# A change to a kernel

A Trainium2 kernel in raw Bass. Each change is traced through the code before it is run; then its result is given, and at the end why.

## The inputs

From the reference program:

~~~python
kernel_name = 'mk_conv_seq_d1_conv_nhwc96_fe286c'
_drawn_inputs = setup_inputs
def setup_inputs(seed: int = 0):
    np.random.seed(seed)
    _w = jnp.asarray
    def _rec_inputs():
        import jax
        import jax.numpy as jnp
        _gk = jax.random.key(seed)
        x = -9.26e-05 + 0.9999 * jax.random.normal(jax.random.fold_in(_gk, 1), (8, 512, 96, 96), jnp.float32)
        return x
    x = _rec_inputs()
    def _L0_conv_setup():
        import jax, jax.numpy as jnp
        import numpy as np
        B, C, H, W = (8, 512, 96, 96)
        CQ = C // 8
        NEG = jnp.float32(1e+30)
        ks = jax.random.split(jax.random.key(seed), 8)
        s = 0.05
        return {'x': jax.random.normal(ks[0], (B, C, H, W), jnp.float32), 'Wq': jax.random.normal(ks[1], (CQ, C), jnp.float32) * s, 'bq': jnp.zeros((CQ,), jnp.float32), 'Wk': jax.random.normal(ks[2], (CQ, C), jnp.float32) * s, 'bk': jnp.zeros((CQ,), jnp.float32), 'Wv': jax.random.normal(ks[3], (C, C), jnp.float32) * s, 'bv': jnp.zeros((C,), jnp.float32), 'gamma': jnp.full((1,), 0.1, jnp.float32)}
    _L0_conv_all = _L0_conv_setup()
    _L0_conv_in = {k: v for k, v in _L0_conv_all.items() if k in ('Wq', 'bq', 'Wk', 'bk', 'Wv', 'bv', 'gamma', )}
    del _L0_conv_all
    return {
        "x": x,
        "L0_conv_Wq": _L0_conv_in["Wq"],
        "L0_conv_bq": _L0_conv_in["bq"],
        "L0_conv_Wk": _L0_conv_in["Wk"],
        "L0_conv_bk": _L0_conv_in["bk"],
        "L0_conv_Wv": _L0_conv_in["Wv"],
        "L0_conv_bv": _L0_conv_in["bv"],
        "L0_conv_gamma": _L0_conv_in["gamma"],
    }
def setup_inputs(seed=0):
    import zlib
    import numpy as np
    out = dict(_drawn_inputs(seed))
    spreads = {'L0_conv_bq': (0.0, 0.321), 'L0_conv_bk': (0.0, 0.8), 'L0_conv_bv': (0.0, 0.8)}
    factors = {}
    for name, (base, spread) in spreads.items():
        noise = np.random.default_rng([zlib.crc32(name.encode()), seed]).standard_normal(out[name].shape)
        drawn = base * np.exp(spread * noise) if base else spread * noise
        out[name] = jnp.asarray(drawn.astype(out[name].dtype))
    for name, factor in factors.items():
        out[name] = (out[name] * factor).astype(out[name].dtype)
    return out
~~~

## The kernel

This version passes the check below. Parts that the changes do not touch are left out, as marked.

~~~python
from contextlib import ExitStack
import concourse.bass as bass
from concourse import mybir
# ... lines 4 to 9 stand in the diff
N = 96
POS = N * N
ROWS = 4
CP = ROWS * N
CHUNKS = N // ROWS
ERING = 4
PRING = 3
PIECE = 2
PIECES = N // PIECE
# ... lines 19 to 25 stand in the diff
def a_chunks(n):
    return [2 * (n - A_FIRST), 2 * (n - A_FIRST) + 1] if A_FIRST <= n <= A_LAST else []
def b_groups(n):
# ... lines 29 to 32 left out
def criss_cross_attention(nc, x, x_col, x_row, wqk_t, wv_t, bqk, bv, gamma, out):
    B = x.shape[0]
    C = wv_t.shape[0]
    CT = C // P
    CQ = wqk_t.shape[1] // 2
    assert x.shape[1] == CHUNKS and x.shape[2] == P and x.shape[3] == CT * CP and 2 * CQ == P
# ... lines 39 to 45 stand in the diff
            return (at or ctx).enter_context(nc.sbuf_tensor(name, shape, dt))
        def sem(name):
            return ctx.enter_context(nc.semaphore(name))
# ... lines 49 to 58 stand in the diff
            Sx_first = sb("Sx_first", [P, 2, CT, CP], F32R, s2)
            raw_v = sb("raw_v", [P, CT, C], F32, s2)
            raw_qk = sb("raw_qk", [P, CT, P], F32, s2)
        Y = sb("Y", [P, CHUNKS + 1, CT, CP])
        SX_SLOTS, E_SLOT, KQ_SLOT, KG_SLOT = (2, 3), 4, 5, 11
        Wv_hi = sb("Wv_hi", [P, CT, C], F32R)
        Wv_lo = sb("Wv_lo", [P, CT, C], F32R)
        Wqk_hi = sb("Wqk_hi", [P, CT, P], F32R)
        Wqk_lo = sb("Wqk_lo", [P, CT, P], F32R)
        XT_r = sb("XT_r", [P, RRING, PIECE, C])
# ... lines 69 to 88 stand in the diff
            return Sx_first if a == 0 and m % 2 else Sx
        def qk_ps(a, m):
            return bank[3] if a == 0 and m % 2 else bank[5]
        def er_ps(a, m):
# ... lines 93 to 98 stand in the diff
        wqk_in, wv_in, small_in = sem("wqk_in"), sem("wv_in"), sem("small_in")
        w_hi_made, w_lo_made, gbv_made = sem("w_hi_made"), sem("w_lo_made"), sem("gbv_made")
        ident_made, zeros_made = sem("ident_made"), sem("zeros_made")
        xt_zeroed, kg_zeroed = sem("xt_zeroed"), sem("kg_zeroed")
        xa_in = [sem(f"xa_in{j}") for j in range(2)]
        xa_first_in = [sem(f"xa_first_in{j}") for j in range(4)]
        x_hi_made, x_lo_made, x_half_used = sem("x_hi_made"), sem("x_lo_made"), sem("x_half_used")
        qk_summed, kq_evicted = sem("qk_summed"), sem("kq_evicted")
        q_gathered, k_gathered = sem("q_gathered"), sem("k_gathered")
        e_summed, e_maxed, e_shifted = sem("e_summed"), sem("e_maxed"), sem("e_shifted")
# ... lines 109 to 117 stand in the diff
        c_moved_dve, c_moved_act, r_added = sem("c_moved_dve"), sem("c_moved_act"), sem("r_added")
        y_hi_made, y_lo_made = sem("y_hi_made"), sem("y_lo_made")
        proj_summed, out_made = sem("proj_summed"), sem("out_made")
# ... lines 121 to 129 stand in the diff
            return n + START[s]
        def e_no(a, i):
            return a * (2 * CHUNKS) + i + 1
        def p_no(b, i):
            return b * (2 * CHUNKS) + i + 1
        def o_no(b, i):
            return b * (2 * N) + i + 1
        def out_landed(eng, b, n):
            eng.wait_ge(out_stored[n % 2], past(out_stored[n % 2], 16 * (b * (CHUNKS // 2) + n // 2 + 1)))
        def e_landed(eng, a, i):
            eng.wait_ge(e_stored[i % ERING], past(e_stored[i % ERING], 16 * (a * (2 * CHUNKS // ERING) + i // ERING + 1)))
# ... lines 141 to 147 left out
        def _(sp):
            for s in by_dma:
                sp.sem_inc(s, START[s])
            def load_xa(a, m):
                if m >= 2:
                    sp.wait_ge(x_lo_made, past(x_lo_made, (a * CHUNKS + m - 1) * HALVES))
                else:
                    out_landed(sp, a - 1, m)
                sp.dma_start(XA[:, m % 2, :, :].rearrange("p t n -> p (t n)"), x[a, m, :, :]).then_inc(xa_in[m % 2], 16)
            def load_xa_first(m):
                if m >= 4:
                    sp.wait_ge(x_lo_made, past(x_lo_made, (m - 3) * HALVES))
# ... lines 160 to 176 stand in the diff
                    sp.wait_ge(o_summed, past(o_summed, o_no(b, -1)))
                elif i < CRING:
                    sp.wait_ge(proj_summed, past(proj_summed, b * (CHUNKS * CT)))
                else:
                    sp.wait_ge(o_summed, past(o_summed, o_no(b, (i - CRING) * PIECE + PIECE - 1)))
                sp.dma_start(column_piece(i)[0:N, :, :], x_col[b, :, i * PIECE:(i + 1) * PIECE, :])\
                    .then_inc(xtc_in[i % CRING], 16)
            def load_xtr(b, i):
                if i < RRING:
                    sp.wait_ge(o_summed, past(o_summed, o_no(b, (PIECES - CRING + i) * PIECE + PIECE - 1)))
                else:
                    sp.wait_ge(o_summed, past(o_summed, o_no(b, N + (i - RRING) * PIECE + PIECE - 1)))
                sp.dma_start(XT_r[0:N, i % RRING, :, :], x_row[b, :, i * PIECE:(i + 1) * PIECE, :])\
                    .then_inc(xtr_in[i % RRING], 16)
            def load_xres(b, n):
                if n in (0, CHUNKS - 1):
                    sp.wait_ge(x_lo_made, past(x_lo_made, min(b + (1 if n == 0 else 2), B) * CHUNKS * HALVES))
                    out_landed(sp, b - 1 if n == 0 else b, CHUNKS - 1 if n == 0 else 0)
                else:
                    sp.wait_ge(y_lo_made, past(y_lo_made, (b * CHUNKS + n) * HALVES))
                sp.dma_start(Y[:, out_slot(n), :, :].rearrange("p t n -> p (t n)"), x[b, n, :, :])\
                    .then_inc(xres_in[n % 2], 16)
            def store_out(b, n):
                sp.wait_ge(out_made, past(out_made, (b * CHUNKS + n + 1) * CT))
# ... lines 201 to 220 left out
            def row_stage(b, more):
# ... lines 222 to 226 left out
                for n in range(CHUNKS):
                    a_now = a_chunks(n) if more else []
                    b_now = b_groups(n) if more else []
# ... lines 230 to 281 left out
            def last(b):
# ... lines 283 to 285 left out
            for j in range(2):
                sp.wait_ge(out_stored[j], past(out_stored[j], 16 * (CHUNKS // 2) * B))
        @block.gpsimd
        def _(pool):
            for s in by_pool:
                pool.sem_inc(s, START[s])
            def gather_k(a, g):
                if g == 0:
                    pool.wait_ge(kq_evicted, past(kq_evicted, (a + 1) * CHUNKS))
                    pool.wait_ge(kg_zeroed, a + 1)
                pool.wait_ge(e_summed, past(e_summed, e_no(a, CHUNKS + g - 2)))
# ... lines 297 to 299 left out
            def zero_kg(a, before=True):
                if before:
                    out_landed(pool, a - 1, KG_SLOT)
                    pool.wait_ge(p_scaled, past(p_scaled, p_no(a - 1, CHUNKS + B_FIRST + 3)))
                nc.gpsimd.memset(Kg[CQ:P, :, :], 0.0).then_inc(kg_zeroed, 1)
# ... lines 305 to 321 stand in the diff
            def column_stage(b):
                for i in range(PRING):
                    scale(b, i)
                zero_xt(b)
                for g in range(CHUNKS):
                    scale(b, g + PRING)
            def row_stage(b, more):
                scale(b, CHUNKS + 3)
                for n in range(CHUNKS):
                    b_now = b_groups(n) if more else []
# ... lines 332 to 345 left out
            def prologue():
                nc.gpsimd.memset(ident[:, :], 0.0).then_inc(ident_made, 1)
                pool.wait_ge(ident_made, 1)
                nc.gpsimd.affine_select(out=ident[:, :], in_=ident[:, :], compare_op=ALU.not_equal, fill=1.0,
                                        base=0, pattern=[[-1, N]], channel_multiplier=1).then_inc(ident_made, 1)
# ... lines 351 to 366 left out
            def last(b):
# ... lines 368 to 371 left out
        def _(act):
            for s in by_act:
                act.sem_inc(s, START[s])
            def round_x(a, m):
# ... lines 376 to 382 left out
                for h, cts in enumerate(halves):
                    if h == 0:
                        act.wait_ge(x_half_used, past(x_half_used, a * CHUNKS + m + 1 - turns(a)))
                    else:
                        act.wait_ge(qk_summed, past(qk_summed, a * CHUNKS + m + 1 - turns(a)))
                    nc.scalar.activation(sx(a, m)[:, 0, cts, :], xa(a, m)[:, cts, :], ACT.Copy).then_inc(x_hi_made, 1)
            def evict_kq(a, m, before=True):
                ps = qk_ps(a, m)
                act.wait_ge(qk_summed, past(qk_summed, a * CHUNKS + m + 1))
                act.wait_ge(e_summed, past(e_summed, e_no(a, m - 2)))
                if m % 4 == 0 and before:
                    out_landed(act, a - 1, KQ_SLOT + m // 4)
                nc.scalar.activation(KQ[:, m * CP:(m + 1) * CP], ps[:, 0:CP], ACT.Identity, bias=bqk_sb[:, :])
                nc.scalar.activation(Q[0:CQ, m % 2, :], ps[CQ:P, 0:CP], ACT.Identity, bias=bqk_sb[CQ:P, :])\
# ... lines 397 to 403 stand in the diff
                    act.wait_ge(kq_evicted, past(kq_evicted, (a + 1) * CHUNKS))
                act.wait_ge(e_summed, past(e_summed, e_no(a, CHUNKS + g - 2)))
# ... lines 406 to 423 stand in the diff
                if n == 0:
# ... lines 425 to 435 stand in the diff
                for i in range(ERING):
# ... lines 437 to 449 stand in the diff
                    if a_now:
                        evict_kq(b + 1, a_now[0])
                        round_x(b + 1, a_now[1])
                        exponentials(b + 1, a_now[0])
                        evict_kq(b + 1, a_now[1])
                    if more and n + 1 == A_FIRST:
# ... lines 456 to 458 left out
                    if b_now and b_now[0] == 0:
                        gather_q(b + 1, 0)
                        gather_q(b + 1, 1)
                    for g in b_now[:3]:
                        if g + 2 < CHUNKS:
                            gather_q(b + 1, g + 2)
# ... lines 465 to 472 stand in the diff
                        if g + 2 < CHUNKS:
# ... lines 474 to 479 stand in the diff
                nc.scalar.activation(Wqk_hi[:, :, :], raw_qk[:, :, :], ACT.Copy).then_inc(w_hi_made, 1)
                round_x(0, 0)
                round_x(0, 1)
                act.wait_ge(small_in, 48)
                for m in range(CHUNKS):
                    evict_kq(0, m, before=False)
# ... lines 486 to 491 left out
                gather_q(0, 1)
                for g in range(CHUNKS):
# ... lines 494 to 499 stand in the diff
                row_stage(b, True)
            def last(b):
                column_stage(b)
                row_stage(b, False)
            batches(act, prologue, whole, last)
        @block.vector
        def _(dve):
            for s in by_dve:
                dve.sem_inc(s, START[s])
            def low_x(a, m):
                for h, cts in enumerate(halves):
                    dve.wait_ge(x_hi_made, past(x_hi_made, (a * CHUNKS + m) * HALVES + h + 1))
                    nc.vector.tensor_tensor(sx(a, m)[:, 1, cts, :], xa(a, m)[:, cts, :],
                                            sx(a, m)[:, 0, cts, :].bitcast(F32), ALU.subtract).then_inc(x_lo_made, 1)
            def low_y(b, n, h):
                dve.wait_ge(y_hi_made, past(y_hi_made, (b * CHUNKS + n) * HALVES + h + 1))
                nc.vector.tensor_tensor(Sy[:, 1, halves[h], :], Y[:, n + 1, halves[h], :],
                                        Sy[:, 0, halves[h], :].bitcast(F32), ALU.subtract).then_inc(y_lo_made, 1)
            def shift(a, i, before=True):
# ... lines 519 to 532 stand in the diff
                if along:
# ... lines 534 to 578 stand in the diff
                at = Y[:, n + 1, :, r * N:(r + 1) * N]
                nc.vector.tensor_tensor(at, or_ps[i % RBANKS][:, 0:CT * N].rearrange("p (t n) -> p t n", t=CT), at,
                                        ALU.add).then_inc(r_added, 1)
            def finish(b, n, c):
                dve.wait_ge(proj_summed, past(proj_summed, (b * CHUNKS + n) * CT + c + 1))
                if c == 0:
                    j = n % 2
                    dve.wait_ge(xres_in[j], past(xres_in[j], 16 * (b * (CHUNKS // 2) + n // 2 + 1)))
                at = Y[:, out_slot(n), c, :]
# ... lines 588 to 604 stand in the diff
                low_y(b, 0, 1)
                add_row(b, 1, 2)
                add_row(b, 1, 3)
                for n in range(CHUNKS):
# ... lines 609 to 614 stand in the diff
                    if b_now and b_now[0]:
                        sum_z(b + 1, CHUNKS + b_now[0] - 1)
                    if a_now:
                        low_x(b + 1, a_now[1])
                        shift(b + 1, a_now[0])
                    if b_now:
# ... lines 621 to 635 stand in the diff
                            low_x(b + 1, a_now[1] + 1)
                        shift(b + 1, a_now[1])
                    if b_now:
# ... lines 639 to 645 stand in the diff
                    if n + 2 < CHUNKS:
                        add_row(b, n + 2, 0)
                    if n + 1 < CHUNKS:
# ... lines 649 to 655 stand in the diff
                        add_row(b, n + 2, 2)
                        add_row(b, n + 2, 3)
                    if a_now:
                        sum_z(b + 1, a_now[1])
                    for g in b_now[4:]:
                        shift(b + 1, CHUNKS + g)
                        sum_z(b + 1, CHUNKS + g - 1)
            def prologue():
                dve.wait_ge(w_hi_made, 1)
                nc.vector.tensor_tensor(Wqk_lo[:, :, :], raw_qk[:, :, :], Wqk_hi[:, :, :].bitcast(F32),
                                        ALU.subtract).then_inc(w_lo_made, 1)
# ... lines 667 to 678 left out
                nc.vector.tensor_tensor(Wv_lo[:, :, :], raw_v[:, :, :], Wv_hi[:, :, :].bitcast(F32), ALU.subtract)\
                    .then_inc(w_lo_made, 1)
                dve.wait_ge(small_in, 48)
                nc.vector.tensor_scalar(bv_sb[:, :], bv_sb[:, :], gamma_sb[:, 0:1], None, ALU.mult)\
# ... lines 683 to 695 stand in the diff
            def last(b):
                column_stage(b)
                row_stage(b, False)
            batches(dve, prologue, whole, last)
        @block.tensor
        def _(pe):
            for s in by_pe:
                pe.sem_inc(s, START[s])
            def project_kq(a, m):
                ps = qk_ps(a, m)
                pe.wait_ge(kq_evicted, past(kq_evicted, a * CHUNKS + m + 1 - turns(a)))
                if m == 0:
                    pe.wait_ge(f_made, past(f_made, a * 2))
                for ct in range(CT):
                    if ct % (CT // HALVES) == 0:
                        pe.wait_ge(x_lo_made, past(x_lo_made, (a * CHUNKS + m) * HALVES + ct // (CT // HALVES) + 1))
                    for n, (w, lo) in enumerate(((Wqk_hi, 0), (Wqk_hi, 1), (Wqk_lo, 0))):
                        last = nc.tensor.matmul(ps[:, 0:CP], w[:, ct, :], sx(a, m)[:, lo, ct, :],
                                                start=(ct == 0 and n == 0), stop=(ct == CT - 1 and n == 2))
                    if ct == CT // HALVES - 1:
                        last.then_inc(x_half_used, 1)
                last.then_inc(qk_summed, 1)
            def row_energies(a, m):
                pe.wait_ge(kq_evicted, past(kq_evicted, a * CHUNKS + m + 1))
                pe.wait_ge(e_shifted, past(e_shifted, e_no(a, m - turns(a))))
                for r in range(ROWS):
                    last = nc.tensor.matmul(er_ps(a, m)[0:N, r * N:(r + 1) * N], Q[:, m % 2, r * N:(r + 1) * N],
                                            KQ[:, m * CP + r * N:m * CP + (r + 1) * N], start=True, stop=True)
                last.then_inc(e_summed, 1)
            def column_energies(a, g):
                pe.wait_ge(q_gathered, past(q_gathered, a * CHUNKS + g + 1))
                pe.wait_ge(k_gathered, past(k_gathered, a * CHUNKS + g + 1))
                pe.wait_ge(e_shifted, past(e_shifted, e_no(a, CHUNKS + g - 2)))
                for r in range(ROWS):
                    last = nc.tensor.matmul(ec_ps[g % 2][0:N, r * N:(r + 1) * N], Q[:, g % 2, r * N:(r + 1) * N],
                                            Kg[:, g % 2, r * N:(r + 1) * N], start=True, stop=True)
# ... lines 732 to 754 stand in the diff
                moved = c_moved_act if r % 2 else c_moved_dve
                pe.wait_ge(moved, past(moved, b * (N // 2) + (i - CBANKS) // 2 + 1))
                for ct in range(CT):
                    last = nc.tensor.matmul(oc_ps[i % CBANKS][:, ct * N:(ct + 1) * N],
                                            column_piece(j)[:, u, ct * P:(ct + 1) * P], Pt[:, g % 2, r * N:(r + 1) * N],
                                            start=True, stop=True)
                last.then_inc(o_summed, 1)
            def attend_row(b, n, r):
# ... lines 763 to 775 stand in the diff
                    last = nc.tensor.matmul(or_ps[i % RBANKS][:, ct * N:(ct + 1) * N],
                                            XT_r[:, j % RRING, u, ct * P:(ct + 1) * P],
                                            Pt[:, n % 2, r * N:(r + 1) * N], start=True, stop=True)
                last.then_inc(o_summed, 1)
            def project(b, n, c):
                pe.wait_ge(out_made, past(out_made, (b * CHUNKS + n) * CT + c - 1))
                at = slice(c * P, (c + 1) * P)
                for ct in range(CT):
                    if c == 0 and ct % (CT // HALVES) == 0:
                        pe.wait_ge(y_lo_made, past(y_lo_made, (b * CHUNKS + n) * HALVES + ct // (CT // HALVES) + 1))
                    for k, (w, lo) in enumerate(((Wv_hi, 0), (Wv_hi, 1), (Wv_lo, 0))):
                        last = nc.tensor.matmul(proj_ps[c % 2][:, 0:CP], w[:, ct, at], Sy[:, lo, ct, :],
# ... lines 788 to 805 stand in the diff
                    a_now = a_chunks(n) if more else []
                    b_now = b_groups(n) if more else []
                    turn_now = more and n == CHUNKS - 1
                    if a_now:
                        project_kq(b + 1, a_now[0])
                    project(b, n, 0)
                    if a_now:
# ... lines 813 to 819 stand in the diff
                        project_kq(b + 1, a_now[1])
                    if b_now:
                        column_energies(b + 1, b_now[1])
                    project(b, n, 2)
                    if a_now:
                        row_energies(b + 1, a_now[1])
# ... lines 826 to 835 stand in the diff
                    if b_now:
                        column_energies(b + 1, b_now[3])
# ... lines 838 to 842 left out
            def prologue():
# ... lines 844 to 850 left out
                for g in range(CHUNKS):
                    column_energies(0, g)
# ... lines 853 to 859 stand in the diff
            def last(b):
                column_stage(b)
                row_stage(b, False)
            batches(pe, prologue, whole, last)
def kernel(**inputs):
# ... lines 865 to 869 left out
    B, C, H, W = x.shape
# ... lines 871 to 888 left out
~~~

## The check

Each version is built for the chip and then run in the instruction-level simulator with its race detector on. The run must end, and the outputs must be finite and agree with the reference within bounds. A version can fail by a data race, a semaphore race, a deadlock, NaN or inf, wrong values, a read of memory that it has not written, or a refusal by the build. The simulator fills memory that was never written with NaN and refuses most reads of bytes that still belong to an earlier tile.

## Change 1, to the kernel above

~~~diff
--- before.py
+++ after.py
@@ -4,6 +4,7 @@
 ALU = mybir.AluOpType
 ACT = mybir.ActivationFunctionType
 AX_X = mybir.AxisListType.X
+AX_XY = mybir.AxisListType.XY
 F32 = mybir.dt.float32
 F32R = mybir.dt.float32r
 P = 128
@@ -19,7 +20,9 @@
 CRING = 6
 RRING = 3
 CBANKS = 4
-RBANKS = 3
+RBANKS = 4
+BLOCK = 32
+BLOCKS = N // BLOCK
 A_FIRST, A_LAST = 6, 17
 B_FIRST, B_LAST = 18, 22
 B_EACH = 5
@@ -39,7 +42,7 @@
     HALVES = 2
     halves = [slice(h * CT // HALVES, (h + 1) * CT // HALVES) for h in range(HALVES)]
     SLOT = CT * CP
-    e_dram = nc.dram_tensor("e_scratch", (2, B, N, N, N), F32, kind="Internal").ap()
+    e_dram = nc.dram_tensor("e_scratch", (2, B, CHUNKS, BLOCKS, N, ROWS * BLOCK), F32, kind="Internal").ap()
     ctx = ExitStack()
     with ctx:
         def sb(name, shape, dt=F32, at=None):
@@ -49,10 +52,12 @@
         with ExitStack() as s1:
             XA = sb("XA", [P, 2, CT, CP], F32, s1)
             Sx = sb("Sx", [P, 2, CT, CP], F32R, s1)
-            E = sb("E", [P, ERING, ROWS, N], F32, s1)
+            E = sb("E", [P, ERING, CP], F32, s1)
             KQ = sb("KQ", [P, POS], F32, s1)
             Kg = sb("Kg", [P, 2, CP], F32, s1)
             st = sb("st", [P, 4, N], F32, s1)
+            mx_c = sb("mx_c", [P, N], F32, s1)
+            zs_c = sb("zs_c", [P, N], F32, s1)
         with ExitStack() as s2:
             sb("below_first", [P, 12, CT, CP], F32, s2)
             XA_first = sb("XA_first", [P, 2, CT, CP], F32, s2)
@@ -69,20 +74,21 @@
         with ExitStack() as s3:
             XT_c = sb("XT_c", [P, CRING - RRING, PIECE, C], F32, s3)
         Sy = sb("Sy", [P, 2, CT, CP], F32R)
-        Pe = sb("Pe", [N, PRING, ROWS, N])
+        Pe = sb("Pe", [N, PRING, CP])
         Pt = sb("Pt", [P, 2, CP])
         Q = sb("Q", [P, 2, CP])
-        mx = sb("mx", [N, 2, N])
-        zs = sb("zs", [N, 2, N])
-        F = sb("F", [N, 2, N])
+        with ExitStack() as s4:
+            mx_r = sb("mx_r", [N, N], F32, s4)
+            zs_r = sb("zs_r", [N, N], F32, s4)
+        F = sb("F", [N, 2, BLOCKS, N])
         ident = sb("ident", [N, N])
         bqk_sb = sb("bqk_sb", [P, 1])
         gamma_sb = sb("gamma_sb", [P, 1])
         bv_sb = sb("bv_sb", [P, CT])
         bank = [ctx.enter_context(nc.psum_tensor(f"bank{i}", [P, 512], F32)) for i in range(8)]
-        oc_ps, or_ps, proj_ps = (*bank[0:3], bank[5]), bank[0:RBANKS], bank[3:5]
-        ec_ps, t_ps = bank[5:7], bank[7]
-        st_ps, f_ps = bank[5], bank[6]
+        oc_ps, or_ps, proj_ps = (*bank[0:3], bank[5]), (bank[7], *bank[0:3]), bank[3:5]
+        ec_ps, st_ps = bank[5:7], bank[7][0:N, 0:2 * N].rearrange("p (k n) -> p k n", k=2)
+        f_ps = (bank[6][0:N, 0:BLOCKS * N], bank[7][0:N, 2 * N:(2 + BLOCKS) * N])
         def xa(a, m):
             return XA_first[:, m % 4 - 2, :, :] if a == 0 and m % 4 >= 2 else XA[:, m % 2, :, :]
         def sx(a, m):
@@ -93,6 +99,16 @@
             return bank[4] if a == 0 and m % 2 else bank[6]
         def turns(a):
             return 2 if a == 0 else 1
+        def mx(along):
+            return mx_r[:, :] if along else mx_c[0:N, :]
+        def zs(along):
+            return zs_r[:, :] if along else zs_c[0:N, :]
+        def by_row(at):
+            return at.rearrange("p (b r f) -> p r b f", b=BLOCKS, r=ROWS)
+        def by_block(at):
+            return at.rearrange("p (b r f) -> p b r f", b=BLOCKS, r=ROWS)
+        def per_block(at):
+            return at.rearrange("k (p q) -> k q p", q=BLOCKS).unsqueeze(2).to_broadcast((N, BLOCKS, BLOCKS, BLOCK))
         def column_piece(i):
             j = i % CRING
             return XT_r[:, j, :, :] if j < RRING else XT_c[:, j - RRING, :, :]
@@ -109,9 +125,9 @@
         e_exped, c_masked, z_summed = sem("e_exped"), sem("c_masked"), sem("z_summed")
         e_stored = [sem(f"e_stored{j}") for j in range(ERING)]
         st_turned, st_step, st_exped = sem("st_turned"), sem("st_step"), sem("st_exped")
-        f_turned, f_made = sem("f_turned"), sem("f_made")
+        f_chooser, f_ready, f_turned, f_made = sem("f_chooser"), sem("f_ready"), sem("f_turned"), sem("f_made")
         p_in = [sem(f"p_in{j}") for j in range(PRING)]
-        p_scaled, p_turned, pt_made = sem("p_scaled"), sem("p_turned"), sem("pt_made")
+        p_scaled, p_turned = sem("p_scaled"), sem("p_turned")
         xtc_in = [sem(f"xtc_in{j}") for j in range(CRING)]
         xtr_in = [sem(f"xtr_in{j}") for j in range(RRING)]
         o_summed = sem("o_summed")
@@ -121,9 +137,9 @@
         xres_in = [sem(f"xres_in{j}") for j in range(2)]
         out_stored = [sem(f"out_stored{j}") for j in range(2)]
         by_dma = (*xa_in, *xa_first_in, *e_stored, *p_in, *xtc_in, *xtr_in, *xres_in, *out_stored)
-        by_pe = (x_half_used, qk_summed, e_summed, p_turned, o_summed, proj_summed)
-        by_act = (x_hi_made, kq_evicted, q_gathered, e_exped, pt_made, c_moved_act, y_hi_made)
-        by_dve = (x_lo_made, e_maxed, e_shifted, z_summed, c_moved_dve, r_added, y_lo_made, out_made, f_made)
+        by_pe = (x_half_used, qk_summed, e_summed, o_summed, proj_summed)
+        by_act = (x_hi_made, kq_evicted, q_gathered, e_exped, c_moved_act, y_hi_made)
+        by_dve = (x_lo_made, e_maxed, e_shifted, z_summed, p_turned, c_moved_dve, r_added, y_lo_made, out_made, f_made)
         by_pool = (k_gathered, c_masked, p_scaled)
         START = {**{s: 16 for s in by_dma}, **{s: 8 for s in (*by_pe, *by_act, *by_dve, *by_pool)}}
         def past(s, n):
@@ -160,17 +176,20 @@
                 sp.dma_start(xa(0, m).rearrange("p t n -> p (t n)"), x[0, m, :, :]).then_inc(xa_first_in[m % 4], 16)
             def store_row_energies(a, m):
                 sp.wait_ge(e_exped, past(e_exped, e_no(a, m)))
-                sp.dma_start(e_dram[1, a, :, m * ROWS:(m + 1) * ROWS, :], E[0:N, m % ERING, :, :])\
+                sp.dma_start(e_dram[1, a, m, :, :, :].rearrange("b i x -> i b x"),
+                             E[0:N, m % ERING, :].rearrange("p (b x) -> p b x", b=BLOCKS))\
                     .then_inc(e_stored[m % ERING], 16)
             def store_column_energies(a, g):
                 sp.wait_ge(c_masked, past(c_masked, a * CHUNKS + g + 1))
-                sp.dma_start(e_dram[0, a, :, g * ROWS:(g + 1) * ROWS, :], E[0:N, g % ERING, :, :])\
+                sp.dma_start(e_dram[0, a, g, :, :, :].rearrange("b i x -> i b x"),
+                             E[0:N, g % ERING, :].rearrange("p (b x) -> p b x", b=BLOCKS))\
                     .then_inc(e_stored[g % ERING], 16)
             def load_p(b, i):
                 along, n = i // CHUNKS, i % CHUNKS
                 sp.wait_ge(p_turned, past(p_turned, p_no(b, i - PRING)))
                 e_landed(sp, b, n if along else CHUNKS + n)
-                sp.dma_start(Pe[:, i % PRING, :, :], e_dram[along, b, :, n * ROWS:(n + 1) * ROWS, :])\
+                sp.dma_start(Pe[:, i % PRING, :],
+                             e_dram[along, b, n, :, :, :].rearrange("b (p q) x -> (b p) (q x)", q=BLOCKS))\
                     .then_inc(p_in[i % PRING], 16)
             def load_xtc(b, i):
                 if i < RRING:
@@ -305,17 +324,18 @@
                 pool.wait_ge(kg_zeroed, a + 1)
             def mask(a, g):
                 pool.wait_ge(e_exped, past(e_exped, e_no(a, CHUNKS + g)))
-                at = E[0:N, g % ERING, :, :]
+                at = by_block(E[0:N, g % ERING, :])
                 nc.gpsimd.affine_select(out=at, in_=at, compare_op=ALU.not_equal, fill=0.0, base=0,
-                                        pattern=[[0, ROWS], [-1, N]], channel_multiplier=1).then_inc(c_masked, 1)
+                                        pattern=[[-BLOCK, BLOCKS], [0, ROWS], [-1, BLOCK]], channel_multiplier=1)\
+                    .then_inc(c_masked, 1)
             def scale(b, i):
                 along, n = i // CHUNKS, i % CHUNKS
                 if n == 0:
                     pool.wait_ge(f_made, past(f_made, b * 2 + along + 1))
                 pool.wait_ge(p_in[i % PRING], past(p_in[i % PRING], 16 * (b * (2 * CHUNKS // PRING) + i // PRING + 1)))
-                f = F[:, along, n * ROWS:(n + 1) * ROWS].unsqueeze(2).to_broadcast((N, ROWS, N))
-                nc.gpsimd.tensor_tensor(Pe[:, i % PRING, :, :], Pe[:, i % PRING, :, :], f, ALU.mult)\
-                    .then_inc(p_scaled, 1)
+                f = F[:, along, :, n * ROWS:(n + 1) * ROWS].unsqueeze(3).to_broadcast((N, BLOCKS, ROWS, BLOCK))
+                at = by_block(Pe[:, i % PRING, :])
+                nc.gpsimd.tensor_tensor(at, at, f, ALU.mult).then_inc(p_scaled, 1)
             def zero_xt(b):
                 pool.wait_ge(proj_summed, past(proj_summed, b * (CHUNKS * CT)))
                 nc.gpsimd.memset(XT_c[N:P, :, :, :], 0.0).then_inc(xt_zeroed, 1)
@@ -397,7 +417,7 @@
                     .then_inc(kq_evicted, 1)
             def exponentials(a, i):
                 act.wait_ge(e_shifted, past(e_shifted, e_no(a, i)))
-                at = E[0:N, i % ERING, :, :]
+                at = E[0:N, i % ERING, :]
                 nc.scalar.activation(at, at, ACT.Exp).then_inc(e_exped, 1)
             def gather_q(a, g):
                 if g == 0:
@@ -406,18 +426,11 @@
                 src = KQ[CQ:P, :].rearrange("p (h w) -> p w h", w=N)[:, g * ROWS:(g + 1) * ROWS, :]
                 nc.scalar.activation(Q[0:CQ, g % 2, :].rearrange("p (w h) -> p w h", w=ROWS), src, ACT.Copy)\
                     .then_inc(q_gathered, 1)
-            def copy_turned(b, i):
-                act.wait_ge(p_turned, past(p_turned, p_no(b, i)))
-                act.wait_ge(o_summed, past(o_summed, o_no(b, (i - 2) * ROWS + ROWS - 1)))
-                nc.scalar.activation(Pt[0:N, i % 2, :], t_ps[0:N, 0:CP], ACT.Copy).then_inc(pt_made, 1)
             def move_column(b, i):
                 act.wait_ge(o_summed, past(o_summed, o_no(b, i)))
                 to = Y[:, 1:, :, :].rearrange("p n t (r w) -> p t n r w", w=N)[:, :, :, :, i]
-                for t in range(CT):
-                    last = nc.scalar.activation(
-                        to[:, t, :, :], oc_ps[i % CBANKS][:, t * N:(t + 1) * N].rearrange("p (n r) -> p n r", r=ROWS),
-                        ACT.Copy)
-                last.then_inc(c_moved_act, 1)
+                nc.scalar.activation(to, oc_ps[i % CBANKS][:, 0:CT * N].rearrange("p (t n r) -> p t n r", t=CT, r=ROWS),
+                                     ACT.Copy).then_inc(c_moved_act, 1)
             def round_y(b, n):
                 act.wait_ge(r_added, past(r_added, b * N + (n + 1) * ROWS))
                 act.wait_ge(proj_summed, past(proj_summed, (b * CHUNKS + n) * CT))
@@ -425,11 +438,14 @@
                     act.wait_ge(o_summed, past(o_summed, o_no(b, N - 1)))
                 for cts in halves:
                     nc.scalar.activation(Sy[:, 0, cts, :], Y[:, n + 1, cts, :], ACT.Copy).then_inc(y_hi_made, 1)
+            def choose_factors(a):
+                act.wait_ge(e_summed, past(e_summed, e_no(a, 2 * CHUNKS - 1)))
+                nc.scalar.activation(Kg[0:N, 0, 0:BLOCKS * N].rearrange("k (q b p) -> k q b p", q=BLOCKS, b=BLOCKS),
+                                     per_block(ident[:, :]), ACT.Copy).then_inc(f_chooser, 1)
             def factors(a):
-                act.wait_ge(st_step, a * 8 + 3)
+                act.wait_ge(st_step, a * 7 + 3)
                 nc.scalar.activation(st[0:N, 1:3, :], st[0:N, 1:3, :], ACT.Exp).then_inc(st_exped, 1)
             def column_stage(b):
-                copy_turned(b, 0)
                 for j in range(2):
                     out_landed(act, b - 1, CHUNKS - 3 + j)
                 act.wait_ge(y_lo_made, past(y_lo_made, b * CHUNKS * HALVES))
@@ -437,13 +453,10 @@
                     e_landed(act, b, 2 * CHUNKS - ERING + i)
                 act.wait_ge(f_made, past(f_made, b * 2 + 2))
                 for g in range(CHUNKS):
-                    copy_turned(b, g + 1)
                     move_column(b, g * ROWS + 1)
                     move_column(b, g * ROWS + 3)
             def row_stage(b, more):
-                copy_turned(b, CHUNKS + 1)
                 round_y(b, 0)
-                copy_turned(b, CHUNKS + 2)
                 for n in range(CHUNKS):
                     a_now = a_chunks(n) if more else []
                     b_now = b_groups(n) if more else []
@@ -465,8 +478,6 @@
                         exponentials(b + 1, CHUNKS + g)
                     if n + 1 < CHUNKS:
                         round_y(b, n + 1)
-                    if n + 3 < CHUNKS:
-                        copy_turned(b, CHUNKS + n + 3)
                     if a_now:
                         exponentials(b + 1, a_now[1])
                     for g in b_now[3:]:
@@ -474,6 +485,7 @@
                             gather_q(b + 1, g + 2)
                         exponentials(b + 1, CHUNKS + g)
                 if more:
+                    choose_factors(b + 1)
                     factors(b + 1)
             def prologue():
                 act.wait_ge(wqk_in, 16)
@@ -494,6 +506,8 @@
                     if g + 2 < CHUNKS:
                         gather_q(0, g + 2)
                     exponentials(0, CHUNKS + g)
+                act.wait_ge(ident_made, 2)
+                choose_factors(0)
                 factors(0)
             def whole(b):
                 column_stage(b)
@@ -519,14 +533,17 @@
                 along, n = 1 - i // CHUNKS, i % CHUNKS
                 src = er_ps(a, n) if along else ec_ps[n % 2]
                 ps = src[0:N, 0:CP].rearrange("p (r n) -> p r n", r=ROWS)
-                m = mx[:, along, n * ROWS:(n + 1) * ROWS]
+                m = mx(along)[:, n * ROWS:(n + 1) * ROWS]
                 dve.wait_ge(e_summed, past(e_summed, e_no(a, i)))
+                if i == CHUNKS and before:
+                    out_landed(dve, a - 1, KG_SLOT)
                 nc.vector.tensor_reduce(m, ps, AX_X, ALU.max).then_inc(e_maxed, 1)
                 if i == 0 and before:
                     out_landed(dve, a - 1, E_SLOT)
                 e_landed(dve, a, i - ERING)
                 dve.wait_ge(e_maxed, past(e_maxed, e_no(a, i)))
-                nc.vector.tensor_tensor(E[0:N, i % ERING, :, :], ps, m.unsqueeze(2).to_broadcast((N, ROWS, N)),
+                nc.vector.tensor_tensor(by_row(E[0:N, i % ERING, :]), ps.rearrange("p r (b f) -> p r b f", b=BLOCKS),
+                                        m.unsqueeze(2).unsqueeze(3).to_broadcast((N, ROWS, BLOCKS, BLOCK)),
                                         ALU.subtract).then_inc(e_shifted, 1)
             def sum_z(a, i):
                 along, n = 1 - i // CHUNKS, i % CHUNKS
@@ -534,45 +551,48 @@
                     dve.wait_ge(e_exped, past(e_exped, e_no(a, i)))
                 else:
                     dve.wait_ge(c_masked, past(c_masked, a * CHUNKS + n + 1))
-                nc.vector.tensor_reduce(zs[:, along, n * ROWS:(n + 1) * ROWS], E[0:N, i % ERING, :, :], AX_X, ALU.add)\
+                nc.vector.tensor_reduce(zs(along)[:, n * ROWS:(n + 1) * ROWS], by_row(E[0:N, i % ERING, :]), AX_XY, ALU.add)\
                     .then_inc(z_summed, 1)
             def factors(a, before=True):
-                turned = st_ps[0:N, 0:2 * N].rearrange("p (k n) -> p k n", k=2)
                 dve.wait_ge(st_turned, a + 1)
+                dve.wait_ge(e_maxed, past(e_maxed, e_no(a, 2 * CHUNKS - 1)))
                 if before:
                     out_landed(dve, a - 1, KG_SLOT)
-                nc.vector.tensor_tensor(st[0:N, 0, :], turned[:, 0, :], mx[:, 0, :], ALU.max).then_inc(st_step, 1)
-                dve.wait_ge(st_step, a * 8 + 1)
-                nc.vector.tensor_tensor(st[0:N, 1, :], mx[:, 0, :], st[0:N, 0, :], ALU.subtract).then_inc(st_step, 1)
-                nc.vector.tensor_tensor(st[0:N, 2, :], turned[:, 0, :], st[0:N, 0, :], ALU.subtract)\
-                    .then_inc(st_step, 1)
-            def factors_of_columns(a):
-                turned = st_ps[0:N, 0:2 * N].rearrange("p (k n) -> p k n", k=2)
-                steps = a * 8
+                nc.vector.tensor_tensor(st[0:N, 0, :], st_ps[:, 0, :], mx(0), ALU.max).then_inc(st_step, 1)
+                dve.wait_ge(st_step, a * 7 + 1)
+                nc.vector.tensor_tensor(st[0:N, 1, :], mx(0), st[0:N, 0, :], ALU.subtract).then_inc(st_step, 1)
+                nc.vector.tensor_tensor(st[0:N, 2, :], st_ps[:, 0, :], st[0:N, 0, :], ALU.subtract).then_inc(st_step, 1)
+            def factors_ready(a):
+                steps = a * 7
+                dve.wait_ge(st_exped, a + 1)
+                nc.vector.tensor_tensor(st[0:N, 3, :], st_ps[:, 1, :], st[0:N, 2, :], ALU.mult).then_inc(st_step, 1)
                 dve.wait_ge(z_summed, past(z_summed, e_no(a, 2 * CHUNKS - 1)))
-                dve.wait_ge(st_exped, a + 1)
-                nc.vector.tensor_tensor(st[0:N, 3, :], turned[:, 1, :], st[0:N, 2, :], ALU.mult).then_inc(st_step, 1)
-                nc.vector.tensor_tensor(st[0:N, 0, :], st[0:N, 1, :], zs[:, 0, :], ALU.mult).then_inc(st_step, 1)
+                nc.vector.tensor_tensor(st[0:N, 0, :], st[0:N, 1, :], zs(0), ALU.mult).then_inc(st_step, 1)
                 dve.wait_ge(st_step, steps + 5)
                 nc.vector.tensor_tensor(st[0:N, 0, :], st[0:N, 0, :], st[0:N, 3, :], ALU.add).then_inc(st_step, 1)
-                nc.vector.tensor_scalar(st[0:N, 1:3, :], st[0:N, 1:3, :], gamma_sb[0:N, 0:1], None, ALU.mult)\
-                    .then_inc(st_step, 1)
+                nc.vector.tensor_scalar(st[0:N, 1:3, :], st[0:N, 1:3, :], gamma_sb[0:N, 0:1], None, ALU.mult)
+                dve.wait_ge(st_step, steps + 6)
+                nc.vector.reciprocal(st[0:N, 3, :], st[0:N, 0, :]).then_inc(st_step, 1)
                 dve.wait_ge(st_step, steps + 7)
-                nc.vector.reciprocal(st[0:N, 3, :], st[0:N, 0, :]).then_inc(st_step, 1)
-                dve.wait_ge(st_step, steps + 8)
+                nc.vector.tensor_tensor(st[0:N, 1, :], st[0:N, 1, :], st[0:N, 3, :], ALU.mult).then_inc(f_ready, 1)
+                nc.vector.tensor_tensor(
+                    Kg[0:N, 1, 0:BLOCKS * N].rearrange("k (q b p) -> k q b p", q=BLOCKS, b=BLOCKS),
+                    per_block(st[0:N, 2, :]), per_block(st[0:N, 3, :]), ALU.mult).then_inc(f_ready, 1)
+            def take_factors(a, along):
+                dve.wait_ge(f_turned, a * 2 + along + 1)
                 dve.wait_ge(p_scaled, past(p_scaled, p_no(a, -1)))
-                nc.vector.tensor_tensor(F[:, 0, :], st[0:N, 1, :], st[0:N, 3, :], ALU.mult).then_inc(f_made, 1)
-                nc.vector.tensor_tensor(st[0:N, 0, :], st[0:N, 2, :], st[0:N, 3, :], ALU.mult).then_inc(f_turned, 1)
-            def factors_of_rows(a):
-                dve.wait_ge(f_turned, a * 2 + 2)
-                nc.vector.tensor_copy(F[:, 1, :], f_ps[0:N, 0:N]).then_inc(f_made, 1)
+                nc.vector.tensor_copy(F[:, along, :, :], f_ps[along].rearrange("p (q n) -> p q n", q=BLOCKS))\
+                    .then_inc(f_made, 1)
+            def turn(b, i):
+                dve.wait_ge(p_scaled, past(p_scaled, p_no(b, i)))
+                dve.wait_ge(o_summed, past(o_summed, o_no(b, (i - 2) * ROWS + ROWS - 1)))
+                nc.vector.transpose(Pt[0:N, i % 2, :].rearrange("j (r p q) -> j q r p", r=ROWS, q=BLOCKS),
+                                    by_block(Pe[:, i % PRING, :])).then_inc(p_turned, 1)
             def move_column(b, i):
                 dve.wait_ge(o_summed, past(o_summed, o_no(b, i)))
                 to = Y[:, 1:, :, :].rearrange("p n t (r w) -> p t n r w", w=N)[:, :, :, :, i]
-                for t in range(CT):
-                    last = nc.vector.tensor_copy(
-                        to[:, t, :, :], oc_ps[i % CBANKS][:, t * N:(t + 1) * N].rearrange("p (n r) -> p n r", r=ROWS))
-                last.then_inc(c_moved_dve, 1)
+                nc.vector.tensor_copy(to, oc_ps[i % CBANKS][:, 0:CT * N].rearrange("p (t n r) -> p t n r", t=CT, r=ROWS))\
+                    .then_inc(c_moved_dve, 1)
             def add_row(b, n, r):
                 i = n * ROWS + r
                 dve.wait_ge(o_summed, past(o_summed, o_no(b, N + i)))
@@ -588,17 +608,23 @@
                 nc.vector.scalar_tensor_tensor(at, proj_ps[c % 2][:, 0:CP], bv_sb[:, c:c + 1], at,
                                                op0=ALU.add, op1=ALU.add).then_inc(out_made, 1)
             def column_stage(b):
+                turn(b, 0)
+                take_factors(b, 1)
                 for j in range(2):
                     out_landed(dve, b - 1, CHUNKS - 3 + j)
                 for i in range(ERING):
                     e_landed(dve, b, 2 * CHUNKS - ERING + i)
                 for g in range(CHUNKS):
+                    turn(b, g + 1)
                     move_column(b, g * ROWS)
                     move_column(b, g * ROWS + 2)
             def row_stage(b, more):
+                turn(b, CHUNKS + 1)
                 dve.wait_ge(c_moved_act, past(c_moved_act, (b + 1) * (N // 2)))
+                dve.wait_ge(c_moved_dve, past(c_moved_dve, (b + 1) * (N // 2)))
                 for r in range(ROWS):
                     add_row(b, 0, r)
+                turn(b, CHUNKS + 2)
                 add_row(b, 1, 0)
                 low_y(b, 0, 0)
                 add_row(b, 1, 1)
@@ -609,6 +635,10 @@
                     a_now = a_chunks(n) if more else []
                     b_now = b_groups(n) if more else []
                     turn_now = more and n == CHUNKS - 1
+                    if turn_now:
+                        shift(b + 1, 2 * CHUNKS - 1)
+                        sum_z(b + 1, 2 * CHUNKS - 2)
+                        factors(b + 1)
                     finish(b, n, 0)
                     if more and n + 1 == A_FIRST:
                         low_x(b + 1, 0)
@@ -621,15 +651,15 @@
                         shift(b + 1, CHUNKS + b_now[0])
                     if turn_now:
                         sum_z(b + 1, 2 * CHUNKS - 1)
-                        factors(b + 1)
+                        factors_ready(b + 1)
                     finish(b, n, 1)
                     if b_now:
                         shift(b + 1, CHUNKS + b_now[1])
                         sum_z(b + 1, CHUNKS + b_now[0])
-                    if turn_now:
-                        factors_of_columns(b + 1)
                     if a_now:
                         sum_z(b + 1, a_now[0])
+                    if n + 3 < CHUNKS:
+                        turn(b, CHUNKS + n + 3)
                     finish(b, n, 2)
                     if a_now:
                         if a_now[1] + 1 < CHUNKS:
@@ -639,7 +669,7 @@
                         shift(b + 1, CHUNKS + b_now[2])
                         sum_z(b + 1, CHUNKS + b_now[1])
                     if turn_now:
-                        factors_of_rows(b + 1)
+                        take_factors(b + 1, 0)
                     finish(b, n, 3)
                     if n + 1 < CHUNKS:
                         low_y(b, n + 1, 0)
@@ -649,7 +679,7 @@
                         low_y(b, n + 1, 1)
                     if n + 2 < CHUNKS:
                         add_row(b, n + 2, 1)
-                    if b_now:
+                    if b_now and CHUNKS - 1 not in b_now:
                         shift(b + 1, CHUNKS + b_now[3])
                         sum_z(b + 1, CHUNKS + b_now[2])
                     if n + 2 < CHUNKS:
@@ -683,13 +713,13 @@
                     .then_inc(gbv_made, 1)
                 dve.wait_ge(gbv_made, 1)
                 for g in range(CHUNKS):
-                    shift(0, CHUNKS + g)
+                    shift(0, CHUNKS + g, before=False)
                     if g:
                         sum_z(0, CHUNKS + g - 1)
                 sum_z(0, 2 * CHUNKS - 1)
                 factors(0, before=False)
-                factors_of_columns(0)
-                factors_of_rows(0)
+                factors_ready(0)
+                take_factors(0, 0)
             def whole(b):
                 column_stage(b)
                 row_stage(b, True)
@@ -732,23 +762,22 @@
                 last.then_inc(e_summed, 1)
             def turn_stats(a):
                 pe.wait_ge(z_summed, past(z_summed, e_no(a, CHUNKS - 1)))
-                pe.wait_ge(e_shifted, past(e_shifted, e_no(a, 2 * CHUNKS - 1)))
-                nc.tensor.transpose(st_ps[0:N, 0:N], mx[:, 1, :], ident[:, :])
-                nc.tensor.transpose(st_ps[0:N, N:2 * N], zs[:, 1, :], ident[:, :]).then_inc(st_turned, 1)
-            def turn_factors(a):
-                pe.wait_ge(f_turned, a * 2 + 1)
-                nc.tensor.transpose(f_ps[0:N, 0:N], st[0:N, 0, :], ident[:, :]).then_inc(f_turned, 1)
-            def turn(b, i):
-                pe.wait_ge(p_scaled, past(p_scaled, p_no(b, i)))
-                pe.wait_ge(pt_made, past(pt_made, p_no(b, i - 1)))
-                for r in range(ROWS):
-                    last = nc.tensor.transpose(t_ps[0:N, r * N:(r + 1) * N], Pe[:, i % PRING, r, :], ident[:, :])
-                last.then_inc(p_turned, 1)
+                pe.wait_ge(r_added, past(r_added, a * N))
+                nc.tensor.transpose(st_ps[:, 0, :], mx(1), ident[:, :])
+                nc.tensor.transpose(st_ps[:, 1, :], zs(1), ident[:, :]).then_inc(st_turned, 1)
+            def turn_factors(a, along):
+                pe.wait_ge(f_ready, a * 2 + along + 1)
+                if not along:
+                    pe.wait_ge(f_chooser, a + 1)
+                for q in range(BLOCKS):
+                    last = nc.tensor.matmul(f_ps[along][:, q * N:(q + 1) * N], Kg[0:N, along, q * N:(q + 1) * N],
+                                            ident[:, :] if along else st[0:N, 1, :], start=True, stop=True)
+                last.then_inc(f_turned, 1)
             def attend_column(b, g, r):
                 i = g * ROWS + r
                 j, u = i // PIECE, i % PIECE
                 if r == 0:
-                    pe.wait_ge(pt_made, past(pt_made, p_no(b, g)))
+                    pe.wait_ge(p_turned, past(p_turned, p_no(b, g)))
                 if u == 0:
                     pe.wait_ge(xtc_in[j % CRING],
                                past(xtc_in[j % CRING], 16 * (b * (PIECES // CRING) + j // CRING + 1)))
@@ -763,13 +792,15 @@
                 i = n * ROWS + r
                 j, u = i // PIECE, i % PIECE
                 if r == 0:
-                    pe.wait_ge(pt_made, past(pt_made, p_no(b, CHUNKS + n)))
+                    pe.wait_ge(p_turned, past(p_turned, p_no(b, CHUNKS + n)))
                 if u == 0:
                     pe.wait_ge(xtr_in[j % RRING],
                                past(xtr_in[j % RRING], 16 * (b * (PIECES // RRING) + j // RRING + 1)))
-                if i < RBANKS:
-                    pe.wait_ge(c_moved_act, past(c_moved_act, (b + 1) * (N // 2)))
-                    pe.wait_ge(c_moved_dve, past(c_moved_dve, (b + 1) * (N // 2)))
+                if i == 0:
+                    pe.wait_ge(f_made, past(f_made, b * 2 + 2))
+                elif i < RBANKS:
+                    moved = c_moved_dve if i % 2 else c_moved_act
+                    pe.wait_ge(moved, past(moved, (b + 1) * (N // 2) - (RBANKS - 1 - i) // 2 - (1 - i % 2)))
                 else:
                     pe.wait_ge(r_added, past(r_added, b * N + i - RBANKS + 1))
                 for ct in range(CT):
@@ -788,18 +819,14 @@
                                                 start=(ct == 0 and k == 0), stop=(ct == CT - 1 and k == 2))
                 last.then_inc(proj_summed, 1)
             def column_stage(b):
-                turn(b, 0)
                 pe.wait_ge(r_added, past(r_added, b * N))
-                pe.wait_ge(f_made, past(f_made, b * 2 + 2))
                 for g in range(CHUNKS):
-                    turn(b, g + 1)
                     for r in range(ROWS):
                         if g * ROWS + r == RRING * PIECE:
                             pe.wait_ge(xt_zeroed, b + 1)
                         attend_column(b, g, r)
             def row_stage(b, more):
                 for n in range(2):
-                    turn(b, CHUNKS + n + 1)
                     for r in range(ROWS):
                         attend_row(b, n, r)
                 for n in range(CHUNKS):
@@ -813,7 +840,7 @@
                         row_energies(b + 1, a_now[0])
                     if b_now:
                         column_energies(b + 1, b_now[0])
-                    if turn_now:
+                    if more and n == CHUNKS - 2:
                         turn_stats(b + 1)
                     project(b, n, 1)
                     if a_now:
@@ -826,10 +853,10 @@
                     if b_now:
                         column_energies(b + 1, b_now[2])
                     if turn_now:
-                        turn_factors(b + 1)
+                        turn_factors(b + 1, 0)
                     project(b, n, 3)
-                    if n + 3 < CHUNKS:
-                        turn(b, CHUNKS + n + 3)
+                    if turn_now:
+                        turn_factors(b + 1, 1)
                     if n + 2 < CHUNKS:
                         attend_row(b, n + 2, 0)
                         attend_row(b, n + 2, 1)
@@ -853,7 +880,8 @@
                 pe.wait_ge(w_lo_made, 2)
                 pe.wait_ge(ident_made, 2)
                 turn_stats(0)
-                turn_factors(0)
+                turn_factors(0, 0)
+                turn_factors(0, 1)
             def whole(b):
                 column_stage(b)
                 row_stage(b, True)
~~~

### Trace

1. The hunks, in order.
- Constants: AX_XY, RBANKS 3 to 4, BLOCK 32, BLOCKS 3.
- e_dram gets shape (2, B, 24, 3, 96, 128). E and Pe become flat [.., 384].
- mx and zs split into mx_c/zs_c (beside st, in s1) and mx_r/zs_r (s4). F becomes [96, 2, 3, 96].
- Banks: or_ps = banks 7,0,1,2; st_ps = bank 7 columns 0..191; f_ps = bank 6 and bank 7 columns 192..479.
- New views by_row, by_block, per_block.
- Semaphores: f_chooser and f_ready new; pt_made gone; p_turned moves from PE to DVE.
- DMA patterns for energies; mask, scale, shift and sum_z on the new views.
- ACT: copy_turned gone, move_column one instruction, choose_factors new.
- DVE: factors reordered, take_factors and turn (block transpose) new, last column group moved to n = 23.
- PE: turn_stats at n = 22, factors by matmul, turn gone, attend waits changed.

2. Energy layout. `store_row_energies` writes E[i, (b x)] to e_dram[.., b, i, x], with x of 128. In E the free order is b (3), r (4), f (32), so column j = 32b + f. `load_p` reads `"b (p q) x -> (b p) (q x)"`: b steps 96*128 = 12288, and p steps 3*128 = 384 with 32 values, 32*384 = 12288, so (b p) merges. Pe partition 32b+p then holds free order q (3), r (4), f (32), with i = 3p + q. Sizes 96 x 384 agree on both sides.

3. Block transpose. The Trainium skill says the VectorE transpose works on 32x32 blocks independently. For block (q, r), partition 32b+p and position f become partition 32b+f and position p. `turn` writes `Pt[...].rearrange("j (r p q) -> j q r p")`, a view of shape (96, 3, 4, 32). Its order is q, r, p, so the input must be walked as q, r, f, which is the storage order "b r f" unpermuted. What does by_block return?

4. `by_row`: `"p (b r f) -> p r b f"`. `by_block`: `"p (b r f) -> p r b f"`. The two strings are identical. So by_block(Pe) has shape (96, 4, 3, 32), not (96, 3, 4, 32). For shift and sum_z, by_row is right: ps viewed "p r (b f)" gives (96, 4, 3, 32), the maximum broadcasts to (96, 4, 3, 32), and the XY reduction leaves (96, 4).

5. The users of by_block, taken in turn.
- `mask`: at is (96, 4, 3, 32), while the pattern is `[[-BLOCK, BLOCKS], [0, ROWS], [-1, BLOCK]]`, counts 3, 4, 32. The diagonal needs i - 32b - f = 0, so dimension 1 must be b.
- `scale`: f broadcasts to (N, BLOCKS, ROWS, BLOCK) = (96, 3, 4, 32), multiplied with at of (96, 4, 3, 32).
- `turn`: output (96, 3, 4, 32), input (96, 4, 3, 32).
All three pair unequal shapes with equal element counts, 384.

6. Could the effect cancel if only streams matter? Run the second block of `turn`: the output's second 32-run is (q=0, r=1). The input's second run is (r=0, b=1), that is q=1 of row 0. Row 1 of Pt would receive row 0's elements. In `mask`, the second run of the pattern is (b=0, r=1), while the data are (r=0, b=1): the test i = f is applied to columns 32..63. The diagonal stays unmasked there and another element is zeroed. In `scale` the second run multiplies q=1, row 0 by the factor of q=0, row 1. These do not cancel. So either the operands are refused for shape, or values are wrong.

7. Factor chain. st_step per batch: 3 in factors, then 4, 5, 6, and 7 by the reciprocal; `a * 7` fits. The unsignalled tensor_scalar on st 1:3 precedes the reciprocal whose count 7 is awaited before st 1 is read, and VectorE is strict FIFO per the Trainium skill, with a held start between. Kg slot 0 is rewritten by choose_factors after e_summed of the last column group; slot 1 after f_ready's inputs, which include that group's maximum. Closed.

8. Row banks. i=1 uses bank 0, last column use 92, the 47th DVE move: 48 - 1 - 0 = 47. i=2, bank 1, use 93, the 47th ACT move: 48 - 0 - 1 = 47. i=3, bank 2, use 94: 48 - 0 - 0 = 48. i=0, bank 7, waits f_made 2b+2, after both f_ps reads. Closed.

9. turn_stats at n=22 waits r_added (b+1)*96. DVE adds row group 23 in its n=21 trip, so bank 7 is released. The last shift moves from n=22 to the start of n=23. ACT's exponential of group 23 follows round_y(b, 23), which depends on adds of earlier trips. No cycle shows.

10. p_turned moves to DVE, and by_dve includes it. load_p waits for p_no(b, i-3), and turn waits o_summed for slot i-2. take_factors(b, 1) runs after turn(b, 0), which needs only factor 0. Closed.

11. Weighing. The by_block fault is certain on every schedule and hits three instructions. Every other elementwise operand pair in the kernel is carefully brought to matching shapes, by rearrange, unsqueeze and to_broadcast, as though a shape agreement is required. The printed lines do not show the builder's test itself. The first of these to be traced is likely to be refused for unequal operand shapes; if only element counts are compared, the outputs come out finite but wrong. The forecast is a refusal at the build, with wrong values as the near alternative.

Verdict before the run: the build refuses it (chance of passing: 4 in 100).

### Result

The version passed the check. It also gave the right result on a Trainium2 chip.

## Why change 1 passed

A near version failed with a data race:

~~~text
RaceCondition: Single-core race (core 0)
READ(Y) without proper synchronization with prior op WRITE(Y) which is DVE instruction #280, but this READ is only synchronized with DVE instructions through #279.
Prior Instruction I-11582 : DVE TensorCopy wait:S[o_summed]>=101 out=[dt.float32@Y_set+1628:[[38400, 128], [384, 4], [1536, 24], [96, 4]]] in=[dt.float32@bank0_set:[[512, 128], [1, 384]]]  update:S[c_moved_dve]++1
Current Instruction I-11590 : DVE TensorTensor wait:S[o_summed]>=105 out=[dt.float32@Y_set+1536:[[38400, 128], [384, 4], [1, 96]]] in=[dt.float32@bank7_set:[[512, 128], [1, 384]], dt.float32@Y_set+1536:[[38400, 128], [384, 4], [1, 96]]] op=AluOpType.add  update:S[r_added]++1
~~~

From that version to this one:

~~~diff
--- before.py
+++ after.py
@@ -622,4 +622,5 @@
                 turn(b, CHUNKS + 1)
                 dve.wait_ge(c_moved_act, past(c_moved_act, (b + 1) * (N // 2)))
+                dve.wait_ge(c_moved_dve, past(c_moved_dve, (b + 1) * (N // 2)))
                 for r in range(ROWS):
                     add_row(b, 0, r)
~~~

The riskiest place is the first row step. The old `attend_row` waited, for every `i < RBANKS`, on all moves of `c_moved_act` and `c_moved_dve`. `add_row` waits on `o_summed`, so those PE waits also ordered the DVE column moves before the DVE reads of `Y`. Now `i == 0` uses bank 7 and waits only for `f_made`, and its `p_turned` wait covers `turn(b, 24)`, issued just before the moves of columns 92 and 94.

The near version shows the gap. DVE #280 waits `o_summed>=101`, which is 8 + 93, so it is the move of column 92 of batch 0. It writes `Y_set+1628`, which is 1536 + 92. The `add_row` at `o_summed>=105`, which is 8 + 97, reads the row at `Y_set+1536` and is ordered only through #279, likely that `turn`.

The added `dve.wait_ge(c_moved_dve, past(c_moved_dve, (b + 1) * (N // 2)))` requires all 48 moves per batch first. The rule is in the message, and in the Trainium skill's VectorE page: the DRAIN does not make a same-engine read-after-write safe. ACT's moves are covered by the neighbouring `c_moved_act` wait.

The trace in hindsight. Step 4 went wrong by misquoting. The diff prints `by_block` as `"p (b r f) -> p b r f"`; only `by_row` ends in `p r b f`. With the printed string, `mask`, `scale` and `turn` all pair shapes (96, 3, 4, 32), matching the pattern counts 3, 4, 32, so steps 5, 6 and 11 fall. Reading the two strings again would have shown it, and the agreement of three users with one order was a further sign.

Step 8 closed the banks with right counts but never asked what now orders DVE's own moves of columns 92 and 94 before `add_row(b, 0, 0)` reads `Y`. The added `c_moved_dve` wait in `row_stage` was not visited.

Step 7's "held start between" is unsupported: the printed operands all start at partition 0, so by the skill's model nothing there is held for a change of quadrant. What stands there is the reciprocal, an intervening DVE instruction whose increment is awaited before `st[0:N, 1, :]` is read.

To carry over. When a PE wait on an engine's progress is narrowed, check whether that engine's own later reads relied on it, since DVE issue order does not make a read-after-write safe. Reread a rearrange string character by character before resting a verdict on it.
